# A change to a kernel

A Trainium2 kernel in raw Bass. Each change is traced through the code before it is run; then its result is given, and at the end why.

## The inputs

From the reference program:

~~~python
kernel_name = 'mk_prb_d1_jaxref_r8_8cc22e'
~~~

The reference program's inputs, by name, type and shape:

~~~text
L0_attn_x: float32 [32, 256, 128]
L0_attn_Wq: float32 [128, 128]
L0_attn_Wk: float32 [128, 128]
L0_attn_Wv: float32 [128, 256]
L0_attn_Wg: float32 [128, 256]
L0_attn_Wgk: float32 [128, 4]
L0_attn_bgk: float32 [4]
L0_attn_Wo: float32 [256, 128]
L0_attn_gnorm_w: float32 [64]
L0_ffn_gate_w: float32 [128, 8]
L0_ffn_w1: float32 [8, 128, 512]
L0_ffn_b1: float32 [8, 512]
L0_ffn_w2: float32 [8, 512, 128]
L0_ffn_b2: float32 [8, 128]
~~~

## The kernel

This version passes the check below. Parts that the changes do not touch are left out, as marked.

~~~python
from contextlib import ExitStack
import concourse.bass as bass
from concourse import mybir
ALU = mybir.AluOpType
ACT = mybir.ActivationFunctionType
AX = mybir.AxisListType
F32 = mybir.dt.float32
BF16 = mybir.dt.bfloat16
I32 = mybir.dt.int32
F32R = mybir.dt.float32r
P = 128
LN_EPS = 1e-5
# ... lines 13 to 18 left out
class Chain:
    def __init__(self, eng, sem, per_step):
        self.eng, self.sem, self.per_step = eng, sem, per_step
    def begin(self, step):
        self.base, self.n = step * self.per_step, 0
# ... lines 24 to 26 left out
    def wait(self):
        self.eng.wait_ge(self.sem, self.base + self.n)
    def end(self):
        assert self.n == self.per_step
def build_layer(nc, x, Wq, Wk, Wv, Wg, Wgk, bgk, Wo, gnorm_w, gate_w, w1, b1, w2, b2, out):
    SEQS, SEQ, D = x.shape
    TOKENS = SEQS * SEQ
    TILES = TOKENS // P
# ... lines 35 to 38 left out
    EXP, _, FF = w1.shape
# ... lines 40 to 55 left out
    CLEARS = 12
    BR = ROWS // CLEARS
    WB = FF + FC + D
    TE = TILES * EXP
    TH = TILES * H
    KC = TE // P
    BAND = (2 * KC - 1) * P
# ... lines 63 to 66 left out
    gc_dram = nc.dram_tensor("decay_rows", [TH, P], F32).ap()
    eq_dram = nc.dram_tensor("decay_exp_rows", [TH, P], F32).ap()
    with ExitStack() as ctx:
# ... lines 70 to 75 left out
        ident = sb("ident", [P, P])
# ... lines 77 to 81 left out
        before = sb("before", [P, P], BF16)
        onesb = sb("onesb", [P, P], BF16)
        band_i = sb("band_i", [P, BAND], I32)
        band = sb("band", [P, BAND], BF16)
# ... lines 86 to 132 left out
        onehot = sb("onehot", [P, TILES, EXP], BF16)
        count = sb("count", [P, KC], BF16)
        count_bc = sb("count_bc", [P, KC, P], BF16)
# ... lines 136 to 138 left out
        base = sb("base", [P, EXP])
# ... lines 140 to 181 left out
        psT = ps("psT", [P, 512])
# ... lines 183 to 185 left out
        small_loaded = sem("small_loaded")
# ... lines 187 to 195 left out
        pool_consts = sem("pool_consts")
# ... lines 197 to 221 left out
        first_band = sem("first_band")
        band_made = sem("band_made")
# ... lines 224 to 227 left out
        w_split = sem("w_split")
# ... lines 229 to 272 left out
        def _(sp):
# ... lines 274 to 277 left out
            sp.dma_start(bgk_bc[:], bgk.partition_broadcast(P)).then_inc(small_loaded, 16)
            for a in range(2):
                sp.dma_start(gn_col[a * DV:(a + 1) * DV, :], gnorm_w.rearrange("(d a) -> d a", a=1)).then_inc(small_loaded, 16)
            sp.dma_start(b1_rows[:], b1.rearrange("e (c f) -> (e c) f", f=P)).then_inc(small_loaded, 16)
            sp.dma_start(wo_raw[:], Wo.rearrange("(a p) d -> p a d", p=P)).then_inc(small_loaded, 16)
# ... lines 283 to 285 left out
            def clear(k):
                sp.dma_start(cleared[:, k:k + 1, :, :].rearrange("p a n c -> p (a n) c"), blank[:]).then_inc(sort_cleared, 16)
# ... lines 288 to 310 left out
            for j in range(2):
                load_eq(0, j)
            def step(i, j):
                s = i * 2 + j
                if inside(i, j, 2, SEQS):
                    sp.wait_ge(qe_ready, s + 1)
                    load_eq(i + 1, j)
                if inside(i, j, -3, SEQS):
                    store_res(*turn(i, j, -3, 2))
                if inside(i, j, 2, SEQS):
                    sp.wait_ge(e_ready, s + 1)
                    load_gc(i + 1, j)
            sp.wait_ge(blank_made, 2)
            step(0, 0)
            clear(0)
            clear(1)
            step(0, 1)
            store_decays(1)
            clear(2)
            clear(3)
            step(1, 0)
            sp.dma_start(w1b[:, :, FF + FC:WB], b2.partition_broadcast(P)).then_inc(w_loaded, 16)
# ... lines 333 to 342 stand in the diff
                    e = bass.ds((i - 3) * 2 + j, 1)
                    sp.dma_start(w1b[:, e, 0:FF], w1[e, :, :].rearrange("e d f -> d e f")).then_inc(w_loaded, 16)
            with sp.Fori(3 + EXP // 2, SEQS // 4 + 1) as i:
                for j in range(2):
                    step(i, j)
            sp.wait_ge(hi_ready, EXP * FC * D // SEQ)
            sp.wait_ge(lo_ready, EXP * FC * D // SEQ)
            with sp.Fori(SEQS // 4 + 1, SEQS // 4 + 1 + EXP // 2) as i:
                for j in range(2):
                    step(i, j)
                    e = bass.ds((i - SEQS // 4 - 1) * 2 + j, 1)
                    for c in range(FC):
                        sp.dma_start(w2_sb[:, e, c, :], w2[e, c * P:(c + 1) * P, :].rearrange("e f d -> f e d")).then_inc(w_loaded, 16)
            with sp.Fori(SEQS // 4 + 1 + EXP // 2, SEQS // 2 - 1) as i:
                for j in range(2):
                    step(i, j)
            def load_block(i, j):
                b = i * R + j
                if not (isinstance(i, int) and i == 0):
                    sp.wait_ge(dve_y, (b - R + 1) * Y_N)
                sp.dma_start(xg[j][:], sorted_dram[bass.ds(b * P, P), :]).then_inc(xg_loaded[j], 16)
            sp.wait_ge(placed, TILES * 16)
            for j in range(R):
                load_block(0, j)
            for s in range(SEQS - 2, SEQS + 1):
                step(s // 2, s % 2)
# ... lines 369 to 378 left out
        def _(pool):
            c = [0]
            def const(ins):
                ins.then_inc(pool_consts, 1)
                c[0] += 1
            nc.gpsimd.memset(neg_half[:], -0.5).then_inc(first_consts, 1)
            nc.gpsimd.memset(ident[:], 1.0).then_inc(first_consts, 1)
            pool.wait_ge(first_consts, 2)
            nc.gpsimd.affine_select(out=ident[:], in_=ident[:], pattern=[[1, P]], compare_op=ALU.is_equal,
                                    fill=0.0, base=0, channel_multiplier=-1).then_inc(first_consts, 1)
            nc.gpsimd.memset(centre[:], 1.0 - 1.0 / D).then_inc(first_consts, 1)
            pool.wait_ge(first_consts, 4)
            nc.gpsimd.affine_select(out=centre[:], in_=centre[:], pattern=[[1, P]], compare_op=ALU.is_equal,
                                    fill=-1.0 / D, base=0, channel_multiplier=-1).then_inc(first_consts, 1)
# ... lines 393 to 397 left out
            const(nc.gpsimd.iota(band_i[:], pattern=[[1, BAND]], base=-(KC - 1) * P + BAND, channel_multiplier=-1))
# ... lines 399 to 405 left out
            for q in range(2):
                const(nc.gpsimd.memset(cb[q][:, 0:EXP], 0.0))
            def rstd_step(u):
                pool.wait_ge(dve_stats, (u + 1) * STATS_N)
                nc.gpsimd.tensor_tensor(rstd[:, u * UT:(u + 1) * UT], vpe[:, u * UT:(u + 1) * UT], neg_half[:, 0:UT], ALU.pow).then_inc(rstd_ready, 1)
            pool.wait_ge(pool_consts, c[0])
            const(nc.gpsimd.affine_select(out=upto[:], in_=upto[:], pattern=[[1, P]], compare_op=ALU.is_ge,
                                          fill=0.0, base=0, channel_multiplier=-1))
            const(nc.gpsimd.affine_select(out=neg_half_ident[:], in_=neg_half_ident[:], pattern=[[1, P]], compare_op=ALU.is_equal,
                                          fill=0.0, base=0, channel_multiplier=-1))
            const(nc.gpsimd.affine_select(out=before[:], in_=before[:], pattern=[[1, P]], compare_op=ALU.is_ge,
                                          fill=0.0, base=-1, channel_multiplier=-1))
            for h in range(H):
                pool.wait_ge(pool_consts, c[0])
                const(nc.gpsimd.memset(headmask[h * DK:(h + 1) * DK, h * DV:(h + 1) * DV], 1.0))
                const(nc.gpsimd.memset(qmask[h * DK:(h + 1) * DK, h % 2:h % 2 + 1], float(DK) ** -0.5))
            pool.wait_ge(pool_consts, c[0])
            rstd_step(0)
            const(nc.gpsimd.iota(iota_i[:], pattern=[[1, P]], base=0, channel_multiplier=0))
            const(nc.gpsimd.iota(ids[:], pattern=[[P, TILES]], base=0, channel_multiplier=1))
            const(nc.gpsimd.iota(rev_i[:], pattern=[[-1, EXP]], base=EXP, channel_multiplier=0))
            assert c[0] == POOL_CONSTS
            for u in range(1, TILES // UT):
                rstd_step(u)
            pool.wait_ge(first_band, 1)
            nc.gpsimd.affine_select(out=band[:], in_=band[:], pattern=[[1, BAND]], compare_op=ALU.is_ge,
                                    fill=0.0, base=-(KC - 1) * P - 1, channel_multiplier=-1).then_inc(band_made, 1)
            def mask_dec(i, j):
                s = i * 2 + j
                pool.wait_ge(e_ready, s + 1)
                pool.sem_inc(tick, 1)
                nc.gpsimd.affine_select(out=E[j][:], in_=E[j][:], pattern=[[0, 2 * H], [1, P]], compare_op=ALU.is_ge,
                                        fill=0.0, base=0, channel_multiplier=-1).then_inc(e_masked, 1)
            def rms_step(i, j):
                s = i * 2 + j
                pool.wait_ge(dve_ms, (s + 1) * MS_N)
                nc.gpsimd.tensor_tensor(rms[:], msn[:], neg_half[:, 0:2 * H], ALU.pow).then_inc(rms_ready, 1)
            def place_rows(s):
                pool.sem_inc(tick, 1)
                for t in range(s * 3, min(s * 3 + 3, TILES)):
                    nc.gpsimd.indirect_dma_start(out=sorted_dram, out_offset=bass.IndirectOffsetOnAxis(ap=pos_i[:, t:t + 1], axis=0),
                                                 in_=x_all[:, t, :], in_offset=None).then_inc(placed, 16)
            def step(s):
                if s < SEQS:
                    mask_dec(*divmod(s, 2))
                if s >= 1:
                    if s >= 2:
                        pool.wait_ge(dve_on, s - 1)
                    rms_step(*divmod(s - 1, 2))
                if s == PLACE_FROM:
                    pool.wait_ge(dve_late, LATE)
                    pool.wait_ge(sort_cleared, CLEARS * 16)
                if s >= PLACE_FROM:
                    place_rows(s - PLACE_FROM)
            for s in range(SEQS + 1):
                step(s)
            def scatter(i, j):
                b = i * R + j
                pool.wait_ge(dve_y, (b + 1) * Y_N)
                pool.wait_ge(sidx_ready, b + 1)
                pool.sem_inc(tick, 1)
                nc.gpsimd.indirect_dma_start(out=out_rows, out_offset=bass.IndirectOffsetOnAxis(ap=sidx[j][:], axis=0),
                                             in_=yw[j][:], in_offset=None, bounds_check=TOKENS - 1, oob_is_err=False,
                                             compute_op=ALU.add).then_inc(scattered[j], 16)
            for j in range(2):
                pool.wait_ge(res_stored[j], SEQS // 2 * 16)
            for j in range(R):
                scatter(0, j)
            with pool.Fori(1, TURNS - 1) as i:
                for j in range(R):
                    scatter(i, j)
            for j in range(TAIL):
                scatter(TURNS - 1, j)
# ... lines 479 to 481 left out
        def _(pe):
            def transpose_x(g):
                pe.wait_ge(x_loaded[g], 16)
                if g >= 2:
                    pe.wait_ge(xT_copied, g - 1)
                for k in range(GT):
                    last = nc.tensor.transpose(psA[:, g % 2, k * P:(k + 1) * P], x_all[:, g * GT + k, 0:D], ident[:])
                last.then_inc(xt_ps_ready, 1)
# ... lines 490 to 492 left out
            def centre_w():
                pe.wait_ge(proj_loaded, 4 * 16)
                nc.tensor.matmul(psQK[:, 0:P], centre[:], wq_sb[:], start=True, stop=True)
                nc.tensor.matmul(psQK[:, P:2 * P], centre[:], wk_sb[:], start=True, stop=True)
                nc.tensor.matmul(psVG[:, 0, :], centre[:], wvg_sb[:], start=True, stop=True).then_inc(w_centred, 1)
            ps_lgT = [psO, psKS, psO, psO]
            ps_lg = [psT, psT, psT, psT]
            def logits(g):
                S, q = divmod(g, GT)
                pe.wait_ge(xT_copied, g + 1)
                if g == 0:
                    pe.wait_ge(wr_padded, 1)
                if q == 0 and S >= 2:
                    pe.wait_ge(lgT_copied, S)
                last = nc.tensor.matmul(ps_lgT[S][:], wr_flat[:, q * P:(q + 1) * P], xT_flat[:, g * GT * P:(g + 1) * GT * P],
                                        start=(q == 0), stop=(q == GT - 1))
                if q == GT - 1:
                    last.then_inc(lgT_ps_ready, 1)
            def logits_back(S):
                pe.wait_ge(lgT_copied, S + 1)
                if S >= 1:
                    pe.wait_ge(lg_copied, S)
                if S == 2:
                    pe.wait_ge(act_decay, 5)
                    pe.wait_ge(dve_route, ROUTE["gdiff0"])
                    pe.wait_ge(b1_copied, 1)
                for k in range(GT):
                    last = nc.tensor.transpose(ps_lg[S][:, k * P:(k + 1) * P], lgT[S % 2][:, k * P:(k + 1) * P], ident[:])
                last.then_inc(lg_ps_ready, 1)
            def decay_sums(a):
                pe.wait_ge(dve_route, ROUTE[f"g{a}"])
                pe.wait_ge(act_decay, a * DECAY_N + 3)
                pe.wait_ge(lg_copied, 2 * a + 2)
                if a == 0:
                    pe.wait_ge(b1_ps_ready, 1)
                nc.tensor.matmul(psT[:, 0:P], g_half[:], upto[:], start=True, stop=False)
                nc.tensor.matmul(psT[:, 0:P], lnv[:].rearrange("p t h -> p (t h)"), neg_half_ident[:], start=False, stop=True)
                nc.tensor.matmul(psT[:, P:P + HC], upto[:], g_half[:], start=True, stop=True)
                nc.tensor.matmul(psT[:, 2 * P:2 * P + HC], sixteenth[:], g_half[:], start=True, stop=True).then_inc(pe_decay, 1)
            def transpose_b1():
                pe.wait_ge(small_loaded, SMALL * 16)
                pe.wait_ge(lg_copied, 2)
                nc.tensor.transpose(psT[:, 3 * P:3 * P + EXP * FC], b1_rows[:], ident[0:EXP * FC, 0:EXP * FC]).then_inc(b1_ps_ready, 1)
            oh = onehot[:].rearrange("p t e -> p (t e)")
            def count_tokens():
                pe.wait_ge(dve_route, ROUTE["onehot"])
                for a in range(KC):
                    last = nc.tensor.matmul(psT[:, 2 * P + a:2 * P + a + 1], oh[:, a * P:(a + 1) * P], onesb[:, 0:1], start=True, stop=True)
                last.then_inc(count_ready, 1)
            def count_totals():
                pe.wait_ge(dve_route, ROUTE["count"])
                pe.wait_ge(band_made, 1)
                for a in range(KC):
                    last = nc.tensor.matmul(psT[:, 2 * P:2 * P + EXP], count_bc[:, a, :], band[:, BAND - EXP:BAND], start=(a == 0), stop=(a == KC - 1))
                last.then_inc(total_ready, 1)
            def slots(n):
                at = slice(n * TE // 2, (n + 1) * TE // 2)
                pe.wait_ge(dve_route, ROUTE["count"])
                nc.tensor.matmul(psT[:, 2 * P:4 * P], before[:], oh[:, at], start=True, stop=False)
                for a in range(KC):
                    b = (KC - 1 - a) * P + n * TE // 2
                    last = nc.tensor.matmul(psT[:, 2 * P:4 * P], count_bc[:, a, :], band[:, b:b + TE // 2], start=False, stop=(a == KC - 1))
                last.then_inc(slot_ready, 1)
            def proj_qk(i, j):
                s = i * 2 + j
                pe.wait_ge(hi_ready, s + 1)
                pe.wait_ge(lo_ready, s + 1)
                parts = [(x_hi[j], w_hi), (x_hi[j], w_lo), (x_lo[j], w_hi)]
                if not (isinstance(i, int) and s == 0):
                    pe.wait_ge(qk_copied, s)
                    pe.wait_ge(qe_ready, s)
                for a in range(2):
                    for n, (xp, wp) in enumerate(parts):
                        last = nc.tensor.matmul(psQK[:, a * SEQ:(a + 1) * SEQ], wp[:, a * P:(a + 1) * P], xp[:], start=(n == 0), stop=(n == 2))
                last.then_inc(qk_ready, 1)
            def proj_vg(i, j):
                s = i * 2 + j
                parts = [(x_hi[j], w_hi), (x_hi[j], w_lo), (x_lo[j], w_hi)]
                if not (isinstance(i, int) and s == 0):
                    pe.wait_ge(v_copied, s)
                    pe.wait_ge(th_ready, s)
                    pe.wait_ge(gate_ready, s)
                for k in range(2):
                    for n, (xp, wp) in enumerate(parts):
                        last = nc.tensor.matmul(psVG[:, k, :], xp[:, k * P:(k + 1) * P], wp[:, 2 * P:], start=(n == 0), stop=(n == 2))
                last.then_inc(vg_ready, 1)
            def scores(i, j):
                s = i * 2 + j
                pe.wait_ge(qk_copied, s + 1)
                nc.tensor.transpose(psKS[:, 0:P], kT[:, 0:P], ident[:]).then_inc(k0_ready, 1)
# ... lines 583 to 591 left out
            def state(i, j):
                s = i * 2 + j
                pe.wait_ge(kd_ready, s + 1)
                pe.wait_ge(v_copied, s + 1)
                nc.tensor.matmul(psKS[:, HV:2 * HV], kd[:], v_sb[j][:, 0, :], start=True, stop=True).then_inc(s_ready, 1)
# ... lines 597 to 614 left out
            def transpose_on(i, j):
# ... lines 616 to 619 left out
                for k in range(2):
                    for a in range(2):
                        last = nc.tensor.transpose(psT[:, (2 * k + a) * P:(2 * k + a + 1) * P], on[:, k, a * P:(a + 1) * P], ident[:])
                last.then_inc(oT_ps_ready, 1)
            def project_out(i, j):
                s = i * 2 + j
                pe.wait_ge(oT_copied, s + 1)
                for k in range(2):
                    for a in range(2):
                        last = nc.tensor.matmul(psT[:, k * D:(k + 1) * D], oT[:, 2 * k + a, :], wo_sb[:, a, :],
                                                start=(a == 0), stop=(a == 1))
                last.then_inc(wo_ready, 1)
            def step(i, j, extra=None):
                if inside(i, j, 0, SEQS):
                    scores(i, j)
                if inside(i, j, 1, SEQS):
                    proj_qk(*turn(i, j, 1, 2))
                    proj_vg(*turn(i, j, 1, 2))
                if inside(i, j, 0, SEQS):
                    state(i, j)
                if inside(i, j, -2, SEQS):
                    project_out(*turn(i, j, -2, 2))
                if extra:
                    extra()
                if inside(i, j, 0, SEQS):
                    outputs(i, j)
                if inside(i, j, -1, SEQS):
                    transpose_on(*turn(i, j, -1, 2))
# ... lines 648 to 701 stand in the diff
            pe.wait_ge(dve_route, ROUTE["gdiff1"])
            transpose_on(0, 0)
            pe.wait_ge(wo_scaled, 2)
            step(1, 0, extra=count_tokens)
            step(1, 1, extra=count_totals)
            step(2, 0, extra=lambda: slots(0))
            step(2, 1, extra=lambda: slots(1))
            with pe.Fori(3, SEQS // 2 - 1) as i:
                for j in range(2):
                    step(i, j)
            last = SEQS // 2 - 1
            step(last, 0)
            psXT = [psQK, psKS]
            psY = [psA[:, 0, :], psA[:, 1, :]]
            def transpose_rows(i, j):
                b = i * R + j
                pe.wait_ge(xgn_ready, b + 1)
                if not (isinstance(i, int) and b < 2):
                    pe.wait_ge(xgT_copied, b - 1)
                nc.tensor.transpose(psXT[j % 2][:, 0:P], xgn[j % 4][:], ident[:]).then_inc(xgT_ps_ready, 1)
            def layer1(i, j):
                b = i * R + j
# ... lines 724 to 756 left out
            state(last, 1)
# ... lines 758 to 777 left out
        def _(act):
# ... lines 779 to 787 left out
            def copy_xT(g):
                act.wait_ge(xt_ps_ready, g + 1)
                nc.scalar.copy(xT_flat[:, g * GT * P:(g + 1) * GT * P], psA[:, g % 2, :]).then_inc(xT_copied, 1)
# ... lines 791 to 796 left out
            def w_high():
                act.wait_ge(w_centred, 1)
                nc.scalar.copy(w_hi[:, 0:2 * P], psQK[:, 0:2 * P]).then_inc(w_hi_ready, 1)
                nc.scalar.copy(w_hi[:, 2 * P:2 * P + HV], psVG[:, 0, 0:HV]).then_inc(w_hi_ready, 1)
                nc.scalar.activation(w_hi[:, 2 * P + HV:], psVG[:, 0, HV:2 * HV], ACT.Copy, scale=0.5).then_inc(w_hi_ready, 1)
            ps_lgT = [psO, psKS, psO, psO]
            def copy_lgT(S):
                act.wait_ge(lgT_ps_ready, S + 1)
                if S >= 2:
                    act.wait_ge(lg_ps_ready, S - 1)
                nc.scalar.copy(lgT[S % 2], ps_lgT[S][:]).then_inc(lgT_copied, 1)
            def copy_lg(S):
                act.wait_ge(lg_ps_ready, S + 1)
                n = GT * GT
                nc.scalar.copy(lg[:, S * n:(S + 1) * n, :].rearrange("p (g k) n -> p g k n", k=GT),
                               psT[:].rearrange("p (k g n) -> p g k n", g=GT, n=LS)[:, :, :, 0:NL]).then_inc(lg_copied, 1)
            def log_gate(a):
                act.wait_ge(dve_route, ROUTE[f"az{a}"])
                nc.scalar.activation(ez[:], az[:], ACT.Exp, scale=-1.0).then_inc(act_decay, 1)
                act.wait_ge(act_decay, a * DECAY_N + 1)
                nc.scalar.activation(l1[:], ez[:], ACT.Ln, bias=one_col[:, 0:1]).then_inc(act_decay, 1)
                act.wait_ge(dve_stats, (a + 1) * STATS_N * TILES // UT // 2)
                nc.scalar.activation(lnv[:], vpe[:, a * HT:(a + 1) * HT].unsqueeze(2).to_broadcast([P, HT, H]), ACT.Ln).then_inc(act_decay, 1)
            def decay_rows(a):
                act.wait_ge(pe_decay, a + 1)
                nc.scalar.copy(gcT[:, a, :], psT[:, 0:P]).then_inc(act_decay, 1)
            def decay_exps(a):
                nc.scalar.activation(eqT[:, a, :], psT[:, 0:P], ACT.Exp).then_inc(act_decay, 1)
            def decay_keys(a):
                act.wait_ge(dve_route, ROUTE[f"gdiff{a}"])
                nc.scalar.activation(e_k[:, a * HT:(a + 1) * HT, :].rearrange("p t h -> p (t h)"), gdiff[:, a * HC:(a + 1) * HC], ACT.Exp).then_inc(act_decay, 1)
            def copy_b1():
                act.wait_ge(pe_decay, 1)
                nc.scalar.copy(w1b[:, :, FF:FF + FC], psT[:, 3 * P:3 * P + EXP * FC].rearrange("p (e c) -> p e c", c=FC)).then_inc(b1_copied, 1)
            def soft_exps():
                act.wait_ge(dve_route, ROUTE["dr"])
                nc.scalar.activation(ex[:], d_all[:], ACT.Exp).then_inc(ex_ready, 1)
            ngcf = ngc[:].rearrange("p t h -> p (t h)")
            def copy_qk(i, j):
                s = i * 2 + j
                act.wait_ge(qk_ready, s + 1)
                if not (isinstance(i, int) and s == 0):
                    act.wait_ge(k0_ready, s)
                    act.wait_ge(a_ready, s * 2)
                for b in range(2):
                    nc.scalar.activation(qb[:, b, :], psQK[:, 0:SEQ], ACT.Identity, scale=qmask[:, b:b + 1])
                nc.scalar.copy(kT[:], psQK[:, SEQ:2 * SEQ]).then_inc(qk_copied, 1)
# ... lines 844 to 858 left out
            def exp_dec(i, j):
                s = i * 2 + j
                act.wait_ge(gcB_loaded[j], (i + 1) * 16)
                if not (isinstance(i, int) and s < 2):
                    act.wait_ge(p_ready, (s - 1) * 2)
                for k in range(2):
                    for h in range(H):
                        last = nc.scalar.activation(E[j][:, k, h * P:(h + 1) * P], gcB[j][:, k * H + h, :], ACT.Exp,
                                                    bias=ngcf[:, bass.ds((s * 2 + k) * H + h, 1)])
                last.then_inc(e_ready, 1)
# ... lines 869 to 873 left out
                nc.scalar.activation(sq[:].rearrange("p k n -> p (k n)"), psO[:], ACT.Square).then_inc(sq_ready, 1)
            def copy_oT(i, j):
                s = i * 2 + j
                act.wait_ge(oT_ps_ready, s + 1)
                if not (isinstance(i, int) and s == 0):
                    act.wait_ge(wo_ready, s)
                nc.scalar.copy(oT[:].rearrange("p a t -> p (a t)"), psT[:]).then_inc(oT_copied, 1)
            def split_hi(i, j):
                s = i * 2 + j
                nc.scalar.copy(x_hi[j][:], xT_all[:, bass.ds(s, 1), :].rearrange("p a n -> p (a n)")).then_inc(hi_ready, 1)
            def step(i, j):
                if inside(i, j, 1, SEQS):
                    split_hi(*turn(i, j, 1, 2))
                if inside(i, j, 0, SEQS):
                    exp_dec(i, j)
                if inside(i, j, -1, SEQS):
                    square(*turn(i, j, -1, 2))
                if inside(i, j, -2, SEQS):
                    copy_oT(*turn(i, j, -2, 2))
                if inside(i, j, 1, SEQS):
                    copy_qk(*turn(i, j, 1, 2))
                    tanh(*turn(i, j, 1, 2))
# ... lines 896 to 947 stand in the diff
            soft_exps()
            with act.Fori(2, SEQS // 2 - 1) as i:
                for j in range(2):
                    step(i, j)
            last = SEQS // 2 - 1
            for j in range(2):
                step(last, j)
            psXT = [psQK, psKS]
            def copy_rows(i, j):
                b = i * R + j
                act.wait_ge(xgT_ps_ready, b + 1)
                if not (isinstance(i, int) and b < 2):
                    act.wait_ge(h_ready, b - 1)
                nc.scalar.copy(xgT[j % 2][:], psXT[j % 2][:, 0:P]).then_inc(xgT_copied, 1)
            def gelu(i, j):
                b = i * R + j
                act.wait_ge(h_ready, b + 1)
                if not (isinstance(i, int) and b < 2):
                    act.wait_ge(y_ready, b - 1)
                if isinstance(i, int) and b < 2:
                    act.wait_ge(*[(o_ready, SEQS - 1), (gate_ready, SEQS)][b])
# ... lines 969 to 990 left out
        def _(dve):
            c_stats = Chain(dve, dve_stats, STATS_N)
            def statistics(u):
                c_stats.begin(u)
                for g in range(u * UT // GT, (u + 1) * UT // GT):
                    dve.wait_ge(x_loaded[g], 16)
                    for k in range(GT):
                        t = g * GT + k
                        c_stats.up(nc.vector.bn_stats(stats[u % 2][:, t % UT, :], x_all[:, t, 0:D]))
                c_stats.wait()
                dve.sem_inc(tick, 1)
                for k in range(UT):
                    c_stats.up(nc.vector.bn_aggr(mv[:, u * UT + k, :], stats[u % 2][:, k, :]))
                c_stats.wait()
                c_stats.up(nc.vector.tensor_scalar(vpe[:, u * UT:(u + 1) * UT], mv[:, u * UT:(u + 1) * UT, 1], LN_EPS, None, ALU.add))
                c_stats.end()
            def split_lo(i, j):
                s = i * 2 + j
                dve.wait_ge(hi_ready, s + 1)
                nc.vector.tensor_tensor(x_lo[j][:], xT_all[:, bass.ds(s, 1), :].rearrange("p a n -> p (a n)"), x_hi[j][:].bitcast(F32), ALU.subtract).then_inc(lo_ready, 1)
            c = Chain(dve, dve_route, 0)
            c.begin(0)
            def then(ins, name=None):
                c.up(ins)
                if name:
                    assert ROUTE[name] == c.n, (name, c.n)
# ... lines 1017 to 1021 left out
            def w_low():
                dve.wait_ge(w_hi_ready, 1)
                nc.vector.tensor_tensor(w_lo[:, 0:2 * P], psQK[:, 0:2 * P], w_hi[:, 0:2 * P].bitcast(F32), ALU.subtract).then_inc(w_split, 1)
                dve.wait_ge(w_hi_ready, 3)
                nc.vector.tensor_tensor(w_lo[:, 2 * P:2 * P + HV], psVG[:, 0, 0:HV], w_hi[:, 2 * P:2 * P + HV].bitcast(F32), ALU.subtract).then_inc(w_split, 1)
                nc.vector.scalar_tensor_tensor(w_lo[:, 2 * P + HV:], psVG[:, 0, HV:2 * HV], 0.5, w_hi[:, 2 * P + HV:].bitcast(F32), ALU.mult, ALU.subtract).then_inc(w_split, 1)
            def decay_logits(a):
                half = slice(a * HT, (a + 1) * HT)
                dve.wait_ge(lg_copied, 2 * a + 2)
                dve.wait_ge(rstd_ready, (a + 1) * TILES // UT // 2)
                then(nc.vector.tensor_tensor(z[:], lg[:, half, EXP:NL], bc(rstd[:, half].unsqueeze(2), [P, HT, H]), ALU.mult))
                then(nc.vector.tensor_tensor(z[:], z[:], bc(bgk_bc[:].unsqueeze(1), [P, HT, H]), ALU.add))
                then(nc.vector.scalar_tensor_tensor(az[:], zf, -1.0, zf, ALU.mult, ALU.max), f"az{a}")
            def decay_gates(a):
                dve.wait_ge(act_decay, a * DECAY_N + 2)
                then(nc.vector.scalar_tensor_tensor(g_half[:], zf, 0.0, l1[:], ALU.min, ALU.subtract), f"g{a}")
            def decay_terms(a):
                n = ngc[:, a * HT:(a + 1) * HT, :].rearrange("p t h -> p (t h)")
                dve.wait_ge(pe_decay, a + 1)
                dve.wait_ge(act_decay, a * DECAY_N + 5)
                dve.wait_ge(b1_copied, 1)
                then(nc.vector.scalar_tensor_tensor(n, psT[:, P:P + HC], -1.0, lnvf, ALU.mult, ALU.subtract))
                then(nc.vector.tensor_tensor(gdiff[:, a * HC:(a + 1) * HC], psT[:, 2 * P:2 * P + HC], n, ALU.add), f"gdiff{a}")
            def router_logits(a):
                t = a * HT
                m, d, l = lmax[:, t:t + HT], d_all[:, t:t + HT, :], lg[:, t:t + HT, 0:EXP]
                then(nc.vector.tensor_reduce(m, l, AX.X, ALU.max))
                then(nc.vector.tensor_tensor(d, l, bc(m.unsqueeze(2), [P, HT, EXP]), ALU.subtract))
            def choose(a):
                t = a * HT
                v, m = val[:, t:t + HT, :], vmax[:, t:t + HT]
                then(nc.vector.scalar_tensor_tensor(v, d_all[:, t:t + HT, :], 0.0, bc(rev[:].unsqueeze(1), [P, HT, EXP]), ALU.is_equal, ALU.mult))
                then(nc.vector.tensor_reduce(m, v, AX.X, ALU.max))
                then(nc.vector.tensor_tensor(onehot[:, t:t + HT, :], v, bc(m.unsqueeze(2), [P, HT, EXP]), ALU.is_equal), "onehot" if a else None)
            def scale_logits():
                dve.wait_ge(rstd_ready, TILES // UT)
                then(nc.vector.tensor_tensor(d_all[:], d_all[:], bc(rstd[:].unsqueeze(2), [P, TILES, EXP]), ALU.mult), "dr")
            def make_band():
                nc.vector.tensor_scalar(band_i[:], band_i[:], EXP - 1, None, ALU.bitwise_and).then_inc(band_step, 1)
                dve.wait_ge(band_step, 1)
                nc.vector.tensor_scalar(band[:], band_i[:], 0, None, ALU.is_equal).then_inc(first_band, 1)
            def read_counts():
                dve.wait_ge(count_ready, 1)
                then(nc.vector.tensor_copy(count[:], psT[:, 2 * P:2 * P + KC]))
            def spread_counts():
                then(nc.vector.tensor_copy(count_bc[:], bc(count[:].unsqueeze(2), [P, KC, P])), "count")
            def read_totals():
                dve.wait_ge(total_ready, 1)
                then(nc.vector.tensor_scalar(tot_i[:], psT[:, 2 * P:2 * P + EXP], float(P - 1), None, ALU.add))
            def block_starts():
# ... lines 1072 to 1077 left out
                then(nc.vector.tensor_scalar(base[:], cb[a][:, EXP - 1:2 * EXP - 1], float(P), None, ALU.mult))
                assert a == (EXP.bit_length() - 1) % 2
            def read_slots(n):
                half = slice(n * HT, (n + 1) * HT)
                dve.wait_ge(slot_ready, n + 1)
                nc.vector.tensor_tensor(slot_f[:, half, :], psT[:, 2 * P:4 * P].rearrange("p (t e) -> p t e", e=EXP),
                                        bc(base[:].unsqueeze(1), [P, HT, EXP]), ALU.add).then_inc(slot_read, 1)
            def positions():
                dve.wait_ge(slot_read, 2)
                then(nc.vector.tensor_tensor(slot_f[:], slot_f[:], onehot[:], ALU.mult))
                then(nc.vector.tensor_reduce(pos[:], slot_f[:], AX.X, ALU.add), "all")
# ... lines 1089 to 1102 left out
            def scale_wo():
                dve.wait_ge(small_loaded, SMALL * 16)
                for a in range(2):
                    nc.vector.tensor_scalar(wo_sb[:, a, :], wo_raw[:, a, :], gn_col[:, 0:1], float(DV) ** 0.5, ALU.mult, ALU.mult).then_inc(wo_scaled, 1)
            def block_experts():
                late(nc.vector.tensor_copy(iota_f[:], iota_i[:]))
                late(nc.vector.tensor_tensor(isge[:], bc(iota_f[:, 0:BLOCKS].unsqueeze(2), [P, BLOCKS, EXP - 1]),
                                             bc(upto_e[:, 0:EXP - 1].unsqueeze(1), [P, BLOCKS, EXP - 1]), ALU.is_ge))
# ... lines 1111 to 1168 left out
            def residual(i, j):
# ... lines 1170 to 1173 left out
                nc.vector.tensor_tensor(res[j][:], psT[:, 0:2 * D].rearrange("p (k d) -> p k d", d=D), x_all[:, bass.ds(s * 2, 2), 0:D],
                                        ALU.add).then_inc(res_ready, 1)
            def step(i, j, aside=None, read=None):
                s = i * 2 + j
                if inside(i, j, 0, SEQS):
                    make_gate(i, j)
                if inside(i, j, 1, SEQS):
                    split_lo(*turn(i, j, 1, 2))
                if aside:
                    aside()
                if inside(i, j, -1, SEQS):
                    mean_square(*turn(i, j, -1, 2))
                if inside(i, j, 0, SEQS):
                    decay_k(i, j)
                    probs(i, j)
                if inside(i, j, -1, SEQS):
                    gated(*turn(i, j, -1, 2))
                if inside(i, j, 0, SEQS):
                    copy_state(i, j)
                if inside(i, j, -1, SEQS):
                    normed(*turn(i, j, -1, 2))
                if inside(i, j, 1, SEQS):
                    scale_q(*turn(i, j, 1, 2))
                if read:
                    read()
                if inside(i, j, -2, SEQS):
# ... lines 1200 to 1243 stand in the diff
            step(2, 0, aside=block_starts, read=lambda: read_slots(0))
            step(2, 1, aside=row_terms, read=lambda: read_slots(1))
            step(3, 0, aside=positions)
            step(3, 1, aside=sort_data)
            step(4, 0, aside=block_experts)
            step(4, 1)
            c_late.end()
            with dve.Fori(5, SEQS // 2 - 1) as i:
                for j in range(2):
                    step(i, j)
            last = SEQS // 2 - 1
            step(last, 0)
            c_y = Chain(dve, dve_y, Y_N)
            psY = [psA[:, 0, :], psA[:, 1, :]]
            def expert_of(i, j):
                return dve.value_load(be[0:1, bass.ds(i * R + j, 1)], min_val=0, max_val=EXP - 1)
            def copy_w(i, j, e):
                b = i * R + j
                if isinstance(i, int) and b < 4:
                    dve.wait_ge(*[(e_ready, SEQS - 1), (e_ready, SEQS), (p_ready, SEQS * 2 - 2), (p_ready, SEQS * 2)][b])
                else:
                    dve.wait_ge(gelu_done, b - 3)
# ... lines 1266 to 1302 left out
            residual(last - 1, 1)
            norm_rows(0, 1)
            copy_w(0, 1, expert_of(0, 1))
            norm_rows(0, 2)
            copy_w(0, 2, expert_of(0, 2))
            e = expert_of(0, 3)
            mean_square(last, 1)
            gated(last, 1)
            residual(last, 0)
            normed(last, 1)
            e = block_step(0, 0, e)
            residual(last, 1)
            for j in range(1, R):
                e = block_step(0, j, e)
            with dve.Fori(1, TURNS - 1) as i:
                e = expert_of(*turn(i, 0, 3, R))
                for j in range(R):
                    e = block_step(i, j, e)
            e = expert_of(TURNS - 1, 3)
            for j in range(TAIL):
                e = block_step(TURNS - 1, j, e)
POOL_CONSTS = 24
# ... lines 1325 to 1331 stand in the diff
    import numpy as _np
    import concourse.bacc as _bacc
    from concourse import mybir as _mybir
    from concourse.bass_utils import run_bass_kernel_spmd as _run
    nc = _bacc.Bacc("TRN2", target_bir_lowering=False, num_devices=1)
    arrays, args = {}, []
    for name in _INS:
        a = _np.ascontiguousarray(inputs[name])
        arrays[f"in_{name}_dram"] = a
        args.append(nc.dram_tensor(f"in_{name}_dram", a.shape, _mybir.dt.from_np(a.dtype), kind="ExternalInput").ap())
    shape = inputs["L0_attn_x"].shape
    args.append(nc.dram_tensor("out_0_dram", shape, _mybir.dt.float32, kind="ExternalOutput").ap())
    build_layer(nc, *args)
    r = _run(nc, [arrays], core_ids=[0])
    return r.results[0]["out_0_dram"]
~~~

## The check

Each version is built for the chip and then run in the instruction-level simulator with its race detector on. The run must end, and the outputs must be finite and agree with the reference within bounds. A version can fail by a data race, a semaphore race, a deadlock, NaN or inf, wrong values, a read of memory that it has not written, or a refusal by the build. The simulator fills memory that was never written with NaN and refuses most reads of bytes that still belong to an earlier tile.

## Change 1, to the kernel above

~~~diff
--- before.py
+++ after.py
@@ -333,10 +333,10 @@
             step(1, 1)
             sp.wait_ge(gc_stored[1], 16)
             sp.wait_ge(eq_stored[1], 16)
-            for k in range(4, CLEARS):
-                clear(k)
-                if k % 4 == 3:
-                    step((k + 1) // 8 + 1, k // 4 % 2 ^ 1)
+            for j in range(2):
+                for k in range(4):
+                    clear(4 + j * 4 + k)
+                step(2, j)
             with sp.Fori(3, 3 + EXP // 2) as i:
                 for j in range(2):
                     step(i, j)
@@ -648,54 +648,61 @@
             xT_flat = xT_all[:].rearrange("p s n -> p (s n)")
             wr_flat = wr_pad[:].rearrange("p a n -> p (a n)")
             pe.wait_ge(first_consts, 3)
-            for g in range(3):
-                transpose_x(g)
+            for a in range(6):
+                nc.tensor.matmul(psT[:, 0:P], ident[:], ident[:], start=True, stop=True)
+            transpose_x(0)
+            transpose_x(1)
             pe.wait_ge(first_consts, 6)
             centre_wr()
+            transpose_x(2)
+            logits(0)
             transpose_x(3)
-            logits(0)
             logits(1)
             logits(2)
             transpose_x(4)
             logits(3)
-            for g in range(4, 8):
+            centre_w()
+            for g in range(4, 7):
                 transpose_x(g + 1)
                 logits(g)
+            logits(7)
             logits_back(0)
+            transpose_x(8)
             transpose_x(9)
+            logits_back(1)
             transpose_x(10)
-            logits_back(1)
             transpose_x(11)
-            centre_w()
+            logits(8)
+            pe.wait_ge(w_split, 3)
+            proj_qk(0, 0)
+            logits(9)
+            proj_vg(0, 0)
             transpose_x(12)
             transpose_x(13)
-            for g in range(8, 12):
-                logits(g)
-            transpose_x(14)
-            pe.wait_ge(w_split, 3)
             pe.wait_ge(pool_consts, POOL_CONSTS)
-            proj_qk(0, 0)
             transpose_b1()
             decay_sums(0)
+            logits(10)
+            logits(11)
+            transpose_x(14)
             transpose_x(15)
-            proj_vg(0, 0)
             pe.wait_ge(lgT_copied, 2)
             pe.wait_ge(xT_copied, GROUPS)
             scores(0, 0)
             logits(12)
             logits_back(2)
+            proj_qk(0, 1)
+            proj_vg(0, 1)
             for g in range(13, 16):
                 logits(g)
+            state(0, 0)
             logits_back(3)
-            proj_qk(0, 1)
-            proj_vg(0, 1)
-            state(0, 0)
             pe.wait_ge(lgT_copied, 4)
             outputs(0, 0)
             scores(0, 1)
-            decay_sums(1)
             proj_qk(1, 0)
             proj_vg(1, 0)
+            decay_sums(1)
             state(0, 1)
             outputs(0, 1)
             pe.wait_ge(act_decay, DECAY_N + 5)
@@ -896,52 +903,52 @@
                     copy_v(*turn(i, j, 1, 2))
             copy_xT(0)
             copy_xT(1)
-            copy_xT(2)
             pad_wr()
-            copy_xT(3)
-            copy_xT(4)
+            for g in range(2, 5):
+                copy_xT(g)
             copy_lgT(0)
-            for g in range(5, 9):
+            w_high()
+            for g in range(5, 8):
                 copy_xT(g)
             copy_lgT(1)
             copy_lg(0)
+            copy_xT(8)
             copy_xT(9)
-            copy_xT(10)
             copy_lg(1)
-            copy_xT(11)
-            w_high()
             act.wait_ge(xT_copied, 1)
             split_hi(0, 0)
+            copy_xT(10)
+            copy_xT(11)
             log_gate(0)
+            copy_qk(0, 0)
             copy_xT(12)
             copy_xT(13)
+            decay_rows(0)
+            decay_exps(0)
+            copy_b1()
             copy_lgT(2)
             copy_xT(14)
-            copy_qk(0, 0)
-            decay_rows(0)
             copy_xT(15)
-            decay_exps(0)
-            copy_b1()
             tanh(0, 0)
             copy_v(0, 0)
+            decay_keys(0)
             split_hi(0, 1)
-            decay_keys(0)
+            exp_dec(0, 0)
             copy_lg(2)
-            exp_dec(0, 0)
-            copy_lgT(3)
-            copy_lg(3)
             copy_qk(0, 1)
             tanh(0, 1)
             copy_v(0, 1)
-            log_gate(1)
+            copy_lgT(3)
+            copy_lg(3)
             split_hi(1, 0)
             exp_dec(0, 1)
+            log_gate(1)
             square(0, 0)
-            decay_rows(1)
-            decay_exps(1)
             copy_qk(1, 0)
             tanh(1, 0)
             copy_v(1, 0)
+            decay_rows(1)
+            decay_exps(1)
             decay_keys(1)
             step(1, 0)
             step(1, 1)
@@ -1200,44 +1207,44 @@
                     residual(*turn(i, j, -2, 2))
             for u in range(4):
                 statistics(u)
-            dve.wait_ge(pool_consts, POOL_CONSTS)
-            dve.wait_ge(small_loaded, SMALL * 16)
-            statistics(4)
-            statistics(5)
-            decay_logits(0)
             w_low()
             split_lo(0, 0)
+            dve.wait_ge(small_loaded, SMALL * 16)
+            decay_logits(0)
+            statistics(4)
+            decay_gates(0)
+            statistics(5)
+            decay_terms(0)
             statistics(6)
-            decay_gates(0)
+            statistics(7)
+            dve.wait_ge(pool_consts, POOL_CONSTS)
             then(nc.vector.tensor_copy(rev[:], rev_i[:]))
-            router_logits(0)
-            choose(0)
-            statistics(7)
-            decay_terms(0)
-            scale_wo()
-            make_band()
+            split_lo(0, 1)
             scale_q(0, 0)
             make_gate(0, 0)
-            split_lo(0, 1)
             dve.wait_ge(act_decay, DECAY_N)
             decay_k(0, 0)
+            router_logits(0)
             probs(0, 0)
-            decay_logits(1)
-            router_logits(1)
+            scale_wo()
             copy_state(0, 0)
             scale_q(0, 1)
+            decay_logits(1)
             make_gate(0, 1)
-            choose(1)
-            decay_gates(1)
             split_lo(1, 0)
-            decay_terms(1)
+            choose(0)
             mean_square(0, 0)
             decay_k(0, 1)
+            decay_gates(1)
             probs(0, 1)
             gated(0, 0)
             copy_state(0, 1)
             normed(0, 0)
             scale_q(1, 0)
+            decay_terms(1)
+            make_band()
+            router_logits(1)
+            choose(1)
             step(1, 0, aside=scale_logits, read=read_counts)
             step(1, 1, aside=spread_counts, read=read_totals)
             dve.wait_ge(act_decay, 2 * DECAY_N)
@@ -1325,7 +1332,7 @@
 LATE = 5
 SMALL = 5
 PLACE_FROM = 7
-ROUTE = {"az0": 3, "g0": 4, "gdiff0": 12, "az1": 15, "onehot": 20, "g1": 21, "gdiff1": 23, "dr": 24, "count": 26, "all": 35}
+ROUTE = {"az0": 3, "g0": 4, "gdiff0": 6, "az1": 12, "onehot": 23, "g1": 16, "gdiff1": 18, "dr": 24, "count": 26, "all": 35}
 _INS = ["L0_attn_x", "L0_attn_Wq", "L0_attn_Wk", "L0_attn_Wv", "L0_attn_Wg", "L0_attn_Wgk", "L0_attn_bgk", "L0_attn_Wo",
         "L0_attn_gnorm_w", "L0_ffn_gate_w", "L0_ffn_w1", "L0_ffn_b1", "L0_ffn_w2", "L0_ffn_b2"]
 def kernel(**inputs):
~~~

### Trace

1. The hunks in diff order.
   - Sync queue: the loop clearing `cleared` chunks 4 to 11 is rewritten (`sort_cleared`, `step(2, ·)`).
   - PE program: six warm-up matmuls into `psT[:, 0:P]`. `centre_w`, the `transpose_x`/`logits` calls, `proj_*`, `decay_sums(1)`, `state(0, 0)` and `logits_back(3)` move. This touches psA, psO, psKS, psT, psQK and psVG.
   - ACT program: `w_high`, `copy_qk(0, 0)`, the decay rows/exps/keys, `copy_lgT(3)`/`copy_lg(3)` and `log_gate(1)` move.
   - DVE program: `w_low`, the `decay_*` calls, `router_logits`, `choose`, `scale_wo` and `make_band` move, and so does the `pool_consts` wait.
   - `ROUTE`: gdiff0, az1, onehot, g1 and gdiff1 are renumbered.

2. Sync loop. The old code stepped at k = 7 with `(8)//8+1 = 2` and `7//4%2^1 = 0`, giving `step(2, 0)`. At k = 11 it had `12//8+1 = 2` and `11//4%2^1 = 1`, giving `step(2, 1)`. The new code clears 4..7, calls `step(2, 0)`, clears 8..11 and calls `step(2, 1)`. The sequence is identical, and `sort_cleared` still reaches 12*16.

3. Do the new ROUTE numbers match the DVE chain?
   - `decay_logits(0)` gives 3 (az0), `decay_gates(0)` 4 (g0), `decay_terms(0)` 6 (gdiff0).
   - The `rev` copy gives 7 and `router_logits(0)` 9.
   - `decay_logits(1)` gives 12 (az1), `choose(0)` 15, `decay_gates(1)` 16 (g1), `decay_terms(1)` 18 (gdiff1).
   - `router_logits(1)` gives 20, `choose(1)` 23 (onehot), `scale_logits` 24 (dr).
   - All agree, so the build asserts hold there.

4. Warm-up matmuls. `ident` is final after `pe.wait_ge(first_consts, 3)`. The next writer of psT is `logits_back(0)`, also on PE, and the Trainium skill's TensorE page says matmuls start and complete in program order. The first psT reader is `copy_lg(0)` behind `lg_ps_ready`. No conflict follows.

5. Start of PE against ACT.
   - T2 needs `xT_copied` 1 and logits(0) needs `wr_padded`; ACT runs xT0, xT1, `pad_wr`.
   - T4 needs 3 and logits(3) needs 4; ACT then does xT 2..4 and `copy_lgT(0)`.
   - `centre_w` precedes T5, and `w_high` precedes xT5 and waits only for `w_centred`. T5 needs `xT_copied` 4, while ACT has 5.
   - logits(7) gives `lgT_ps_ready` 2, which `copy_lgT(1)` consumes.
   - T8 and T9 need 7 and 8, already reached. `logits_back(1)` needs `lg_copied` 1, which ACT gives before xT8. T10 and T11 need 9 and 10, available before `copy_lg(1)`.
   - This stretch progresses.

6. Is psQK/psVG overwritten before `w_low` has read it? PE has `pe.wait_ge(w_split, 3)` before `proj_qk(0, 0)` and later `proj_vg(0, 0)`. The third `w_split` follows `dve.wait_ge(w_hi_ready, 3)`, so the ACT reads are over too.

7. DVE middle. `decay_logits(0)` needs `lg_copied` 2 and `rstd_ready` 4, and Pool's `rstd_step` 0..3 need only statistics 0..3, issued first. `log_gate(0)` then gets az0, and `decay_gates(0)` gets `act_decay` 2. `decay_sums(0)` needs g0 = 4, `act_decay` 3, `b1_ps_ready` and `lg_copied` 2. `decay_terms(0)` needs `pe_decay` 1, `act_decay` 5 and `b1_copied` 1; ACT's `decay_rows(0)`, `decay_exps(0)` and `copy_b1` come before `copy_lgT(2)`. These resolve.

8. Pool against the moved `make_band`. Pool's program order is: `rstd_step` for u = 1 onward, then `pool.wait_ge(first_band, 1)`, then the band select, and only then `for s in range(SEQS + 1): step(s)`. `first_band` is incremented only by the last line of `make_band`. Before the change `make_band()` stood after `scale_wo()`, ahead of `scale_q(0, 0)` and `probs(0, 0)`. After it, DVE order is `decay_k(0, 0)`, `router_logits(0)`, `probs(0, 0)`, …, `probs(0, 1)`, `gated(0, 0)`, …, `decay_terms(1)`, `make_band()`.

9. Does any DVE call before `make_band` need Pool work behind that wait? Pool's `mask_dec(0, 0)` rewrites `E[0]` in place and increments `e_masked`. ACT's `exp_dec` frees E with `act.wait_ge(p_ready, (s - 1) * 2)`, so the reader of E is the producer of `p_ready`, which is `probs` (two per step). The body of `probs` is left out. To read the masked E it has to follow `e_masked` 1; the mask is an in-place write by another engine.

10. A second edge. `rms_step(0, 0)` runs in Pool `step(1)`, also behind `first_band`. It waits `dve_ms` for `(s + 1) * MS_N`, hence on `mean_square(0, 0)`, and writes `rms` with `rms_ready`. Its consumer is the DVE normalising call `normed(0, 0)`, before `make_band()`. Its body is left out, but the value is needed for that normalisation.

11. Could `first_band` arrive another way? In the printed lines its only increment is `nc.vector.tensor_scalar(band[:], …).then_inc(first_band, 1)`, and `make_band()` is called once. DVE issues its program in order, so a blocked wait in `probs(0, 0)` keeps it from `make_band`. Pool is in order likewise, so it cannot reach `mask_dec(0, 0)`. ACT does supply `e_ready` 1: `exp_dec(0, 0)` follows `decay_keys(0)`, needing gdiff0 = 6, already given. The missing piece is Pool itself.

12. Remaining places. `count_totals` waits `band_made`, later than `make_band` in intent but never reached. `decay_sums(1)` sits after `proj_vg(1, 0)`, matching `log_gate(1)` before `copy_qk(1, 0)`; az1 = 12 comes from `decay_logits(1)`, which also lies past `probs(0, 0)`. With DVE stopped, PE stops at `outputs(0, 0)` or near it, waiting on probabilities.

13. Weighing. The reorderings of PE and ACT check out where printed, and the ROUTE numbers agree. The certain fault is the cycle: DVE at `probs(0, 0)` waits for Pool's masked E, while Pool waits for `first_band`, which DVE gives only after that. It occurs on every schedule. The only unseen link is the wait inside `probs`, and `rms` supplies a second such link. The forecast is a deadlock.

Verdict before the run: it deadlocks (chance of passing: 4 in 100).

### Result

The version deadlocked.

~~~text
DeadlockException: Deadlock detected!
simulate(): machine quiescent with 27 timeline(s) still parked — deadlock:
  core 0 I-1659: parked on SemWait { wait: SyncWait { sync_type: semaphore, id: 197, ant_name: Some("p_ready"), wait_mode: sem_ge_imm, wait_value: Some(2), wait_reg: None }, receive_overhead_ns: 29 }
  core 0 I-3567: parked on SemWait { wait: SyncWait { sync_type: semaphore, id: 161, ant_name: Some("dve_route"), wait_mode: sem_ge_imm, wait_value: Some(12), wait_reg: None }, receive_overhead_ns: 8 }
  core 0 I-4424: parked on SemWait { wait: SyncWait { sync_type: semaphore, id: 204, ant_name: Some("e_masked"), wait_mode: sem_ge_imm, wait_value: Some(1), wait_reg: None }, receive_overhead_ns: 11 }
[cut]
~~~

## Trying a fix

Steps 8, 9 and 11 found it: `e_masked` 1 likely parks DVE in `probs(0, 0)`. `p_ready` 2 is likely PE's `outputs(0, 0)`; `dve_route` 12 is ACT's `log_gate(1)`. Pool's own line is cut. With Pool's order left alone, `make_band()` has to precede `probs(0, 0)`; its former place before `scale_q(0, 0)` does that, and follows the `POOL_CONSTS` wait.

~~~diff
--- before.py
+++ after.py
@@ -1221,4 +1221,5 @@
             then(nc.vector.tensor_copy(rev[:], rev_i[:]))
             split_lo(0, 1)
+            make_band()
             scale_q(0, 0)
             make_gate(0, 0)
@@ -1243,5 +1244,4 @@
             scale_q(1, 0)
             decay_terms(1)
-            make_band()
             router_logits(1)
             choose(1)
~~~

`first_band` now needs only the constants and DVE's earlier work. Pool reaches it after `rstd_step(7)`, whose statistics also come earlier, so `mask_dec(0, 0)` and `rms_step(0, 0)` can follow. `make_band` adds nothing to `dve_route`, so `ROUTE` stands, and it writes only the band tiles. The remaining risk is a race or a second cycle among the other moved calls that the stop hid; the printed waits after it resolve when followed in order. Chance of passing: 88 in 100.

The patched version passed the check.

The check found no cycle and no race in the patched version, which was not run on a chip. The patch cures the fault. It gives up one part of the change, the postponing of `make_band()` past `probs(0, 0)`, so Pool's first mask still stands behind the band. Moving Pool's wait on `first_band` and its band select into its turns might keep the postponement. The owners given for `e_masked` and `p_ready` rest on left-out bodies.

## Why change 1 failed

The rule that decides the case comes from the code: each engine's program meets its waits in order, so a producer may not stand behind work that needs what its waiter does next. Before the change, the early `make_band()` protected Pool's turns. A chip would be harmed: the Trainium skill's debugging page names unsatisfiable semaphore waits as a usual cause of kernel hangs.

The trace in hindsight. The forecast before the first run was right. Step 8 decided it, by setting Pool's wait on `first_band` against the new place of `make_band()`; step 11 closed the other source. The `ROUTE` recount of step 3 holds.

Steps 9 and 10 rested on the left-out bodies of `probs` and `normed`. The parked wait on `e_masked` supports step 9; the `rms` edge of step 10 was not reached and stays unsettled. Step 4's "next writer of psT" and step 5's start rest in part on the left-out `centre_wr` and `pad_wr`. Step 12's stop of PE near `outputs(0, 0)` fits the wait on `p_ready`. The patched version leaves Pool's order alone and puts `make_band()` before `probs(0, 0)`, `gated(0, 0)` and `normed(0, 0)`, so it would break both edges, whatever the left-out bodies hold.

To carry over. When a producer call is moved later in one engine's program, find the engine that waits for its semaphore and list what stands behind that wait. If the moved call now follows work that needs any of it, the two engines deadlock.
